# A change to a kernel

A Trainium2 kernel in raw Bass. Each change is traced through the code before it is run; then its result is given, and at the end why.

## The inputs

From the reference program:

~~~python
kernel_name = 'mk_prb_d4_jaxref_r8_6595e9'
~~~

The reference program's inputs, by name, type and shape:

~~~text
L0_attn_z: float32 [8, 256, 128]
L0_attn_wq: float32 [128, 64]
L0_attn_wk: float32 [128, 64]
L0_attn_wv: float32 [128, 64]
L0_attn_fcq_w: float32 [64, 1024]
L0_attn_fcq_b: float32 [1024]
L0_attn_fck_w: float32 [64, 1024]
L0_attn_fck_b: float32 [1024]
L0_attn_fcv_w: float32 [64, 1024]
L0_attn_fcv_b: float32 [1024]
L0_attn_fco_w: float32 [1024, 128]
L0_attn_fco_b: float32 [128]
L0_ffn_ln_g: float32 [128]
L0_ffn_ln_b: float32 [128]
L0_ffn_w_qkv_l: float32 [128, 1536]
L0_ffn_w_out_l: float32 [512, 128]
L0_ffn_null_q: float32 [128]
L0_ffn_rt_q: float32 [1, 128]
L0_ffn_rt_kv: float32 [1, 128]
L0_ffn_rms_g: float32 [128]
L0_ffn_w_q_h: float32 [128, 512]
L0_ffn_w_kv_h: float32 [128, 8, 128]
L0_ffn_null_kv: float32 [2, 8, 64]
L0_ffn_w_out_h: float32 [512, 128]
L1_attn_Wq: float32 [256, 128]
L1_attn_Wk: float32 [256, 128]
L1_attn_Wv: float32 [1024, 128]
L1_attn_Wk_enc: float32 [256, 128]
L1_attn_Wv_enc: float32 [1024, 128]
L1_attn_Wout: float32 [128, 1024]
L1_ffn_w_router: float32 [8, 128]
L1_ffn_w1: float32 [8, 128, 176]
L1_ffn_w2: float32 [8, 176, 128]
L1_ffn_w3: float32 [8, 128, 176]
L2_attn_w_qkv: float32 [384, 128]
L2_attn_w_proj: float32 [128, 128]
L2_attn_b_proj: float32 [128]
L2_ffn_Wr: float32 [128, 8]
L2_ffn_W1: float32 [8, 128, 512]
L2_ffn_W2: float32 [8, 512, 128]
L3_attn_W_in: float32 [512, 128]
L3_attn_conv_w: float32 [256, 1, 4]
L3_attn_conv_b: float32 [256]
L3_attn_W_x: float32 [33, 256]
L3_attn_A_log: float32 [256, 16]
L3_attn_D_param: float32 [256]
L3_attn_W_dt: float32 [256, 1]
L3_attn_b_dt: float32 [256]
L3_attn_W_out: float32 [128, 256]
L3_ffn_qweights: int32 [6, 128, 128]
L3_ffn_scales: float32 [6, 128, 8]
L3_ffn_biases: float32 [6, 128]
L3_ffn_lora_a: float32 [6, 32, 128]
L3_ffn_lora_b: float32 [6, 128, 32]
L3_ffn_ln_gamma: float32 [3, 128]
L3_ffn_ln_beta: float32 [3, 128]
~~~

## The kernel

This version passes the check below. Parts that the changes do not touch are left out, as marked.

~~~python
from contextlib import ExitStack, contextmanager
import numpy as np
import concourse.bass as bass
from concourse import mybir
F32 = mybir.dt.float32
I32 = mybir.dt.int32
BF16 = mybir.dt.bfloat16
ALU = mybir.AluOpType
ACT = mybir.ActivationFunctionType
AXX = mybir.AxisListType.X
BATCH, SEQ, DIM = 8, 256, 128
P = 128
TOKENS = BATCH * SEQ
TILES = TOKENS // P
SUB = SEQ // P
CHUNK = 512
CHUNKS = TOKENS // CHUNK
CT = CHUNK // P
LN_EPS = 1e-5
HEADS = 16
HD = 64
PAIRS = HEADS // 2
DESCENTS = 50
# ... lines 24 to 29 stand in the diff
L1_E, L1_H = 8, 176
L1_HC = L1_E * L1_H // P
L2_D = 8
L2_E, L2_F = 8, 512
L2_FC = L2_F // P
L3_IN, L3_N, L3_CONV = 256, 16, 4
# ... lines 36 to 43 left out
def signals(nc, *names):
    with ExitStack() as held:
        sems = {n: held.enter_context(nc.semaphore(n)) for n in names}
        yield Names(**sems)
        for s in sems.values():
            nc.sync.sem_clear(s)
        nc.all_engine_barrier()
class Steps:
    def __init__(self, engine, sem):
        self.engine, self.sem, self.n = engine, sem, 0
    def add(self, instruction):
        instruction.then_inc(self.sem, 1)
        self.n += 1
        return self.n
    def wait(self):
        self.engine.wait_ge(self.sem, self.n)
def bank(k, i):
    return k.psum[i]
def layer_norm_stage(nc, k, loads=(), first=None):
    with signals(nc, "x_loaded", "weights_loaded", "dve_step", "moments_ready", "rstd_ready", "tile_normed", "group_turned", "group_saved") as s:
        with nc.Block() as block:
            @block.sync
            def _(sp):
# ... lines 67 to 69 left out
                for dst, src in loads:
                    sp.dma_start(dst, src).then_inc(s.weights_loaded, 16)
# ... lines 72 to 74 left out
            def _(dve):
# ... lines 76 to 88 left out
                for t in range(TILES):
                    nc.vector.tensor_scalar(k.xn[:, t, :], k.x[:, t, :], k.moments[:, t, 0:1], k.rstd[:, t:t + 1],
                                            ALU.subtract, ALU.mult).then_inc(s.tile_normed, 1)
# ... lines 92 to 103 left out
            def _(act):
                act.wait_ge(s.moments_ready, 1)
                nc.scalar.activation(k.rstd[:, :], k.rstd[:, :], ACT.Sqrt).then_inc(s.rstd_ready, 1)
                for g in range(CHUNKS):
                    act.wait_ge(s.group_turned, g + 1)
                    nc.scalar.activation(k.xnT[:, CHUNK * g:CHUNK * (g + 1)], bank(k, g % 2)[:, :], ACT.Copy).then_inc(s.group_saved, 1)
def layer0_prepare_stage(nc, k, w):
    with signals(nc, "dve_step", "moments_ready", "factors_ready", "light_normed", "rms_normed", "turned", "saved", "logits_made", "logits_saved", "route_dve", "route_act",
                 "fused_made", "fused_saved", "nullw_made", "act_step", "pool_step", "scaled", "values_turned", "values_saved",
                 "folded", "folded_saved", "bias_made", "bias_summed", "bias_added", "mask_cast", "null_weighted") as s:
        with nc.Block() as block:
            @block.vector
            def _(dve):
# ... lines 117 to 133 left out
                for t in range(TILES):
                    if t >= 8:
                        dve.wait_ge(s.turned, (t - 8) // CT + 1)
                    nc.vector.tensor_scalar(k.norm8[:, t % 8, :], k.xn[:, t, :], k.moments[:, t, 0:1], k.rstd[:, t:t + 1],
                                            ALU.subtract, ALU.mult).then_inc(s.light_normed, 1)
# ... lines 139 to 145 left out
                nc.vector.reduce_sum(w.null_w[:, :], product.rearrange("p (h e) -> p h e", e=HD), AXX).then_inc(s.null_weighted, 1)
# ... lines 147 to 151 left out
                for j in range(2):
                    rows = slice(HD * j, HD * (j + 1))
                    nc.vector.tensor_copy(w.wo_folded[rows, :, :].rearrange("p o e -> p (o e)"),
                                          k.psum_all[rows, (2 - 2 * j) * CHUNK:(4 - 2 * j) * CHUNK]).then_inc(s.folded_saved, 1)
# ... lines 156 to 162 left out
                for i in range(1, DESCENTS - BATCH * DESCENTS_PER_SEQ):
                    step.wait()
                    descend_dve_first(nc, k).then_inc(s.route_dve, 1)
                    dve.wait_ge(s.route_act, i)
# ... lines 167 to 170 left out
            def _(act):
# ... lines 172 to 174 left out
                for g in range(2 * CHUNKS):
                    light = g < CHUNKS
                    act.wait_ge(s.turned, g + 1)
                    dst = (w.xlT if light else w.xrT)[:, CHUNK * (g % CHUNKS):CHUNK * (g % CHUNKS + 1)]
                    if light:
                        ins = nc.scalar.activation(dst, bank(k, g % 2)[:, :], ACT.Identity, scale=w.cols[:, 0:1], bias=w.cols[:, 1:2])
                    else:
                        ins = nc.scalar.activation(dst, bank(k, g % 2)[:, :], ACT.Copy, scale=w.cols[:, 2:3])
                    ins.then_inc(s.saved, 1)
                for i in range(4):
                    act.wait_ge(s.fused_made, i + 1)
                    nc.scalar.activation(w.fused[:, i // 2, CHUNK * (i % 2):CHUNK * (i % 2 + 1)], bank(k, 2 + i % 2)[:, :], ACT.Copy,
                                         scale=HD ** -0.5 if i < 2 else 1.0).then_inc(s.fused_saved, 1)
# ... lines 188 to 249 left out
def descend_dve_first(nc, k):
    return nc.vector.tensor_scalar(k.route_arg[:, :], k.logits[:, :], k.neg_a[:, :], k.floor_m[:, :], ALU.min, ALU.subtract)
def descend_dve_a(nc, k):
    return nc.vector.tensor_scalar(k.neg_a[:, :], k.route_log[:, :], k.floor_m[:, :], k.logk[:, :], ALU.add, ALU.subtract)
def descend_dve_m(nc, k):
    return nc.vector.tensor_scalar(k.floor_m[:, :], k.neg_a[:, :], k.logit_max[:, :], None, ALU.min)
PT_LAG, PV_LAG = 2, 3
PAIR_BUF, PAIR_TBUF = 3, 2
PBUF = 4
SEQS = BATCH
def attention_jobs(kind):
    before, at = [], [[] for _ in range(SEQS * HEADS + 6)]
# ... lines 262 to 283 left out
def softmax_attention_stage(nc, k, b, c):
    l0, ffn, l2 = c.kind == "l0", c.kind == "l0ffn", c.kind == "l2"
# ... lines 286 to 288 left out
    SB, TB, OB, JB = (0, 1), (3, 4), (5, 6), (7, 2)
    N = SEQS * HEADS
    before, at = attention_jobs(c.kind)
    order = before + [job for jobs in at for job in jobs]
# ... lines 293 to 297 left out
        what, _, i = job
        if what in ("null_probs", "output") or (ffn and what == "values" and i % 2):
# ... lines 300 to 307 left out
    def nulled(g):
        return ffn and g % HEADS >= PAIRS
# ... lines 310 to 315 left out
    with signals(nc, "x_copied", "job_made", "query_saved", "act_saved_job", "dve_saved_job", "head_keys", "scores_ready",
# ... lines 317 to 319 left out
        def wait_saved(engine, job):
            engine.wait_ge(s.act_saved_job if saver(job) == "act" else s.dve_saved_job, saved_count(job))
        def wait_made(engine, job):
            engine.wait_ge(s.job_made, number[job] + 1)
        with nc.Block() as block:
            @block.gpsimd
            def _(pool):
                def copy_inputs(q):
                    if q >= 2:
                        wait_made(pool, last_input_job(q - 2))
                    cols = bass.ds((b * SEQS + q) * SEQ, SEQ)
                    for i, src in enumerate((c.w.xlT, c.w.xrT) if ffn else (k.xnT,)):
                        nc.gpsimd.tensor_copy(k.xb[:, q % 2, i, :], src[:, cols]).then_inc(s.x_copied, 1)
# ... lines 333 to 453 left out
            def _(act):
                def do(job):
                    what, q, i = job
                    jb = job_bank(job)
                    if what == "pair":
                        wait_made(act, job)
                        nc.scalar.activation(k.queryT[:, i, :], jb[:, 0:SEQ], ACT.Identity, scale=HD ** -0.5, bias=c.qbias(i)).then_inc(s.query_saved, 1)
                    elif saver(job) == "act":
                        wait_made(act, job)
                        if what == "values":
                            act.wait_ge(s.weights_picked, 1)
                            ins = nc.scalar.activation(k.values[:, q % 2, i // 2, CHUNK:2 * CHUNK], jb[:, :], ACT.Copy, scale=k.route_b[:, 2, SUB * q + i // 2:SUB * q + i // 2 + 1])
                        elif what == "null_probs":
                            ins = nc.scalar.activation(k.null_probsT[0:8, :], jb[0:8, 0:SEQ], ACT.Copy)
                        elif ffn:
                            ins = nc.scalar.activation(k.yT[:, :, :].rearrange("p g n -> p (g n)"), jb[:, :], ACT.Copy)
                        else:
                            ins = nc.scalar.activation(k.yT[:, 0, :], jb[:, 0:SEQ], ACT.Identity, bias=c.obias)
                        ins.then_inc(s.act_saved_job, 1)
                def exponentials(g):
# ... lines 474 to 476 left out
                    for t in range(SUB):
                        src = k.masked_scores[:, g % 2, t, :] if masked(g) else k.psum[SB[g % 2]][:, SEQ * t:SEQ * (t + 1)]
# ... lines 479 to 484 left out
                def save_out(o):
                    act.wait_ge(s.values_weighed, per_out * (o + 1))
                    nc.scalar.activation(k.outT[:, o // outs % 2, o % outs, :], k.psum[OB[o % 2]][:, 0:SEQ], ACT.Copy).then_inc(s.out_saved, 1)
                def save_turned(g):
                    act.wait_ge(s.turned, g + 1)
                    if g >= 3:
                        act.wait_ge(s.values_weighed, g - 2)
                    nc.scalar.activation(k.probsT[:, g % 3, :, :].rearrange("p a n -> p (a n)"), k.psum[TB[g % 2]][:, :], ACT.Copy)\
                        .then_inc(s.act_turned, 1)
                def descend(i):
                    act.wait_ge(s.route_dve, i + 1)
                    nc.scalar.activation(k.route_exp[:, :], k.route_arg[:, :], ACT.Exp, accum_out=k.route_sum[:, :]).then_inc(s.act_step, 1)
                    act.wait_ge(s.act_step, i + 1)
                    nc.scalar.activation(k.route_log[:, :], k.route_sum[:, :], ACT.Ln).then_inc(s.route_act, 1)
# ... lines 499 to 513 left out
            def _(dve):
                step = Steps(dve, s.dve_step)
                def add_output(job):
                    _, q, _ = job
                    jb = job_bank(job)
                    tile = (b * SEQS + q) * SUB
                    rows = k.x[:, bass.ds(tile, SUB), :]
                    if not ffn:
                        return nc.vector.tensor_tensor(rows, rows, jb[:, 0:SEQ].rearrange("p (t n) -> p t n", t=SUB), ALU.add)
                    for t in range(SUB):
                        i = SUB * q + t
                        step.add(nc.vector.scalar_tensor_tensor(k.mix[:, t, :], jb[:, SEQ + P * t:SEQ + P * (t + 1)], k.route_b[:, 0, i:i + 1],
                                                                k.x[:, bass.ds(tile + t, 1), :].rearrange("p a n -> p (a n)"),
                                                                ALU.mult, ALU.add))
                    step.wait()
                    for t in range(SUB):
                        i = SUB * q + t
                        step.add(nc.vector.scalar_tensor_tensor(k.mix[:, t, :], c.w.null_q[:, :], k.route_b[:, 1, i:i + 1], k.mix[:, t, :],
                                                                ALU.mult, ALU.add))
                    step.wait()
                    return nc.vector.tensor_tensor(rows, k.mix[:, :, :], jb[:, 0:SEQ].rearrange("p (t n) -> p t n", t=SUB), ALU.add)
                def do(job):
# ... lines 536 to 540 left out
                    if what == "pair":
                        dve.wait_ge(s.query_saved, PAIRS * q + i + 1)
                        for j in range(2):
                            rows = slice(HD * j, HD * (j + 1))
                            dst, src = k.keys[rows, 2 * i + j, :], jb[rows, SEQ:2 * SEQ]
                            if l0:
                                ins = nc.vector.tensor_scalar(dst, src, c.w.kbias[rows, i:i + 1], None, ALU.add)
                            else:
                                ins = nc.vector.tensor_copy(dst, src)
                    elif what == "values":
                        t, half = i // 2, i % 2
                        dst = k.values[:, q % 2, t, CHUNK * half:CHUNK * (half + 1)]
                        if l0:
                            ins = nc.vector.tensor_tensor(dst, jb[:, :], c.w.vbias[:, CHUNK * half:CHUNK * (half + 1)], ALU.add)
                        else:
                            ins = nc.vector.tensor_copy(dst, jb[:, :])
                    elif what == "straight":
                        ins = nc.vector.tensor_tensor(k.rot[:, q % 2, :, :], jb[:, :].rearrange("p (i n) -> p i n", i=2), k.rot_cos[:, :, :], ALU.mult)
                    elif what == "swapped":
                        ins = nc.vector.tensor_tensor(k.rot2[:, :, :], jb[:, :].rearrange("p (i n) -> p i n", i=2), k.rot_sin[:, :, :], ALU.mult)
                        ins.then_inc(s.dve_saved_job, 1)
# ... lines 562 to 564 left out
                    elif what == "narrow_values":
                        ins = nc.vector.tensor_copy(c.w.padded_values[:, q % 2, :, :, 0:L2_D],
                                                    jb[:, 0:SEQ].rearrange("p (t h d) -> p t h d", t=SUB, d=L2_D))
                    else:
                        ins = add_output(job)
                    ins.then_inc(s.dve_saved_job, 1)
                def negmax(g):
# ... lines 572 to 574 left out
                    if masked(g):
                        n = PAIRS * (g // HEADS) + h + 1
                        if g >= 2:
                            dve.wait_ge(s.probs_ready, 2 * (g - 1))
# ... lines 579 to 581 left out
                    if not nulled(g):
                        nc.vector.reduce_max(k.negmax[:, h, :], sb, AXX, negate=True).then_inc(s.negmax_ready, 1)
                        return
                    p, j = h // 2, h % 2
                    if j == 0:
                        dve.wait_ge(s.null_scores, null_pairs(g))
                        nc.vector.tensor_copy(k.null_scores[:, p % 2, :], job_bank(("pair", g // HEADS, p))[:, 0:2 * SUB]).then_inc(s.null_taken, 1)
# ... lines 589 to 592 left out
                    nc.vector.scalar_tensor_tensor(k.negmax[:, h, :], null, -1.0, k.key_negmax[:, :], ALU.mult, ALU.min).then_inc(s.negmax_ready, 1)
                    dve.wait_ge(s.negmax_ready, g + 1)
                    nc.vector.tensor_tensor(k.null_arg[:, h - PAIRS, :], null, k.negmax[:, h, :], ALU.add).then_inc(s.null_args, 1)
                def reciprocal(g):
                    h = g % HEADS
                    dve.wait_ge(s.probs_ready, 2 * (g + 1))
# ... lines 599 to 611 left out
                def save_turned(g):
                    dve.wait_ge(s.turned, g + 1)
                    if g >= 3:
                        dve.wait_ge(s.values_weighed, g - 2)
                    nc.vector.tensor_copy(k.probsT[:, g % 3, :, :].rearrange("p a n -> p (a n)"), k.psum[TB[g % 2]][:, :]).then_inc(s.dve_turned, 1)
                def descend(i):
                    if i >= 1:
                        dve.wait_ge(s.route_act, i)
                        step.add(descend_dve_a(nc, k))
                        step.wait()
                        step.add(descend_dve_m(nc, k))
                        step.wait()
                    if i < SEQS * DESCENTS_PER_SEQ:
                        descend_dve_first(nc, k).then_inc(s.route_dve, 1)
                if ffn:
                    nc.vector.tensor_copy(k.route_b[:, :, :], k.route_w[:, :, bass.ds(b * SEQS * SUB, SEQS * SUB)]).then_inc(s.weights_picked, 1)
                    dve.wait_ge(s.weights_picked, 1)
                for job in before:
                    do(job)
                for g in steps:
                    for job in at[g - 1] if g else []:
                        do(job)
# ... lines 634 to 638 left out
                    if l0 and g % 2 == 0 and g // 2 <= SEQS * DESCENTS_PER_SEQ:
                        descend(g // 2)
                    if 0 <= g - PT_LAG < N and not by_act(g - PT_LAG):
                        save_turned(g - PT_LAG)
                for job in at[steps[-1]]:
                    do(job)
def pair_jobs(ffn):
    before, early, late = [], [[] for _ in range(SEQS * PAIRS + 4)], [[] for _ in range(SEQS * PAIRS + 4)]
    for q in range(SEQS):
        for p in range(PAIRS):
            u = PAIRS * q + p
            (before if u < 2 else early[u - 2]).append(("pair", q, p))
        values = [("values", q, i) for i in range(2 * SUB if ffn else 1)] + [("null_scores", q, 0)] * ffn
# ... lines 652 to 665 stand in the diff
    number = {job: i for i, job in enumerate(order)}
    inputs = 2 if ffn else 1
    jb = k.psum[JB]
    def by_act(job):
        what, _, i = job
        return what == "null_probs" or (what == "values" and ffn and i % 2 == 1)
# ... lines 672 to 689 stand in the diff
            engine.wait_ge(s.job_made, number[job] + 1)
# ... lines 691 to 702 stand in the diff
                    what, q, i = job
                    n = number[job]
                    if n >= 1:
                        wait_saved(pe, order[n - 1])
                    xb = k.xb[:, q % 2]
                    if what in ("pair", "values", "null_scores"):
                        pe.wait_ge(s.x_copied, inputs * (q + 1))
                    if what == "pair":
                        src = xb[:, 1 if ffn and i >= 4 else 0, :]
                        nc.tensor.matmul(jb[:, 0:SEQ], c.wq(i), src, start=True, stop=True)
                        last = nc.tensor.matmul(jb[:, SEQ:2 * SEQ], c.wk(i), src, start=True, stop=True)
                    elif what == "values" and ffn:
                        t, half = i // 2, i % 2
                        last = nc.tensor.matmul(jb[:, :], xb[:, half, P * t:P * (t + 1)], c.wv(half), start=True, stop=True)
                    elif what == "values":
                        for t in range(SUB):
                            last = nc.tensor.matmul(jb[:, HD * t:HD * (t + 1)], xb[:, 0, P * t:P * (t + 1)], c.w.wv[:, :], start=True, stop=True)
                    elif what == "null_scores":
                        for t in range(SUB):
                            last = nc.tensor.matmul(jb[:, PAIRS * t:PAIRS * (t + 1)], xb[:, 1, P * t:P * (t + 1)], c.w.null_w[:, :], start=True, stop=True)
                    elif what == "null_probs":
# ... lines 724 to 756 stand in the diff
                    pe.wait_ge(s.probs_normed, 2 * SUB * (u + 1))
                    for j in range(2):
                        if u >= 1:
                            pe.wait_ge(s.turned_saved, 2 * u - 1 + j)
                        for kt in range(SUB):
                            for t in range(SUB):
                                last = nc.tensor.transpose(k.psum[TA + j][:, SEQ * kt + P * t:SEQ * kt + P * (t + 1)],
                                                           k.probs[:, 2 * (u % PAIR_BUF) + j, t, P * kt:P * (kt + 1)], k.ident[:, :])
                        last.then_inc(s.turned, 1)
                def weigh_values(u):
                    q, p = u // PAIRS, u % PAIRS
                    pe.wait_ge(s.turned_saved, 2 * (u + 1))
                    if p == 0:
                        for i in range(2 * SUB - 2, 2 * SUB) if ffn else range(1):
                            wait_saved(pe, ("values", q, i))
                    if u >= 1:
                        pe.wait_ge(s.out_saved, u)
                    for kt in range(SUB):
                        for j in range(2):
# ... lines 776 to 781 stand in the diff
                    if u < U:
                        scores(u)
                    for job in early[u]:
# ... lines 785 to 790 stand in the diff
                        do(job)
            @block.scalar
            def _(act):
                def do(job):
                    what, q, i = job
                    if not by_act(job):
# ... lines 797 to 816 stand in the diff
                        nc.scalar.activation(k.null_exp[:, u % 2, :], k.null_arg[:, u % 2, :], ACT.Exp).then_inc(s.null_exps, 1)
                def save_turned(u):
                    if u >= PAIR_TBUF:
                        act.wait_ge(s.values_weighed, u - PAIR_TBUF + 1)
                    for j in range(2):
                        act.wait_ge(s.turned, 2 * u + j + 1)
                        nc.scalar.activation(k.probsT[:, 2 * (u % PAIR_TBUF) + j, :, :].rearrange("p a n -> p (a n)"), k.psum[TA + j][:, :], ACT.Copy)\
                            .then_inc(s.turned_saved, 1)
                def save_out(u):
# ... lines 826 to 868 stand in the diff
                        return
                    wait_made(dve, job)
                    if what == "pair":
                        pairs = [(k.queryT[:, i, :], 0), (k.keysT[:, i, :], 1)]
                        for dst, n in pairs:
                            src = jb[:, SEQ * n:SEQ * (n + 1)]
                            if ffn:
                                ins = nc.vector.tensor_copy(dst, src)
                            else:
                                ins = nc.vector.tensor_scalar(dst, src, c.w.qkbias[:, n, i:i + 1], None, ALU.add)
                    elif what == "values" and ffn:
# ... lines 880 to 889 stand in the diff
                    return k.null_scores[:, u // PAIRS % 2, :, h:h + 2].rearrange("p t j -> p j t")
                def four(a):
# ... lines 892 to 908 stand in the diff
                    if nulled(u):
                        n = nulled_count(u)
                        dve.wait_ge(s.null_exps, n)
                        nc.vector.tensor_tensor(k.pair_sum[:, u % 2, :], k.pair_sum[:, u % 2, :], k.null_exp[:, u % 2, :], ALU.add).then_inc(s.sums_ready, 1)
                        dve.wait_ge(s.sums_ready, n)
                    nc.vector.reciprocal(k.pair_recip[:, u % 2, :], k.pair_sum[:, u % 2, :]).then_inc(s.recip_ready, 1)
                    dve.wait_ge(s.recip_ready, u + 1)
                    for j in range(2):
                        for t in range(SUB):
                            piece = k.probs[:, 2 * (u % PAIR_BUF) + j, t, :]
                            i = SUB * j + t
                            nc.vector.tensor_scalar(piece, piece, k.pair_recip[:, u % 2, i:i + 1], None, ALU.mult).then_inc(s.probs_normed, 1)
                    if nulled(u):
                        if u % PAIRS == PAIRS // 2 and u >= PAIRS:
                            wait_made(dve, ("null_probs", u // PAIRS - 1, 0))
# ... lines 924 to 952 stand in the diff
            @block.vector
            def _(dve):
                step = Steps(dve, s.dve_step)
                step.add(nc.vector.tensor_scalar(k.logits[:, :], k.logits[:, :], k.neg_a[:, :], 0.0, ALU.subtract, ALU.min))
                step.wait()
                nc.vector.tensor_scalar(k.logits[:, :], k.logits[:, :], -103.0, None, ALU.max).then_inc(s.scored, 1)
                dve.wait_ge(s.exped, 1)
                step.add(nc.vector.tensor_scalar(k.route_arg[:, :], k.route_exp[:, :], -1.0, 1.0, ALU.mult, ALU.add))
                step.wait()
                nc.vector.tensor_tensor(k.route_arg[:, :], k.route_arg[:, :], k.route_exp[:, :], ALU.add).then_inc(s.weighted, 1)
# ... lines 963 to 967 left out
                for b in range(BATCH):
                    for t in range(SUB):
                        mine = k.route_cols[:, 0, t, b:b + 1]
                        i = SUB * b + t
                        if n >= 2:
                            dve.wait_ge(s.dve_step, step.n - 2)
# ... lines 974 to 981 left out
                selected = k.route_w[:, 0, :]
                step.add(nc.vector.tensor_scalar(selected, k.rank[:, 0, :], float(NQ), None, ALU.is_lt))
                step.add(nc.vector.tensor_scalar(k.route_w[:, 1, :], k.rank[:, 0, :], float(NQ), None, ALU.is_ge))
                step.wait()
                by_token = k.route_cols[:, 1, :, :].rearrange("p t r -> p r t")
                step.add(nc.vector.tensor_tensor(selected.rearrange("p (b t) -> p b t", t=SUB), selected.rearrange("p (b t) -> p b t", t=SUB),
                                                 by_token[:, 0:BATCH, :], ALU.mult))
                step.add(nc.vector.tensor_copy(k.route_w[:, 2, :].rearrange("p (b t) -> p b t", t=SUB), by_token[:, BATCH:2 * BATCH, :]))
            @block.scalar
            def _(act):
                act.wait_ge(s.scored, 1)
                nc.scalar.activation(k.route_exp[:, :], k.logits[:, :], ACT.Exp).then_inc(s.exped, 1)
            @block.sync
            def _(sp):
                sp.wait_ge(s.scored, 1)
                sp.dma_start(k.scratch, k.logits[0:BATCH, :]).then_inc(s.sent, 16)
# ... lines 998 to 1010 left out
def taylor_jobs():
    before, at = [], [[] for _ in range(SEQS * HEADS + 6)]
    for q in range(SEQS):
        g = HEADS * q
        first = [("query", q, 0), ("keys", q, 0), ("enc_keys", q, 0)]
        values = [("values", q, 0), ("values", q, 2), ("enc_values", q, 0)]
# ... lines 1017 to 1023 left out
        for i, job in enumerate([("values", q, 1), ("values", q, 3), ("enc_values", q, 1)]):
# ... lines 1025 to 1028 left out
def taylor_attention_stage(nc, k, b, w):
# ... lines 1030 to 1032 left out
    SB, EB, OB, JB = (0, 1), (2, 3), (4, 5), (6, 7)
    WIDE = SEQ + P
    N = SEQS * HEADS
    before, at = taylor_jobs()
    order = before + [job for jobs in at for job in jobs]
# ... lines 1038 to 1045 left out
    with signals(nc, "x_copied", "job_made", "act_saved_job", "dve_saved_job", "head_query", "scores_ready", "squared", "kernel_ready",
                 "sum_begun", "kernel_summed", "weighed", "dve_step", "out_saved") as s:
        def wait_saved(engine, job):
            engine.wait_ge(s.act_saved_job if saver(job) == "act" else s.dve_saved_job, saved_count(job))
        def wait_made(engine, job):
            engine.wait_ge(s.job_made, number[job] + 1)
        with nc.Block() as block:
            @block.gpsimd
            def _(pool):
                def copy_input(q):
                    if q >= 2:
                        wait_made(pool, ("enc_values", q - 2, 1))
                    nc.gpsimd.tensor_copy(k.xb[:, q % 2, 0, :], k.xnT[:, bass.ds((b * SEQS + q) * SEQ, SEQ)]).then_inc(s.x_copied, 1)
# ... lines 1059 to 1084 left out
            def _(pe):
                def do(job):
                    what, q, i = job
                    n = number[job]
                    if n >= 2:
                        wait_saved(pe, order[n - 2])
# ... lines 1091 to 1130 left out
                def weigh(g):
# ... lines 1132 to 1138 left out
                    rows, cols = slice(HD * (h % 2), HD * (h % 2 + 1)), slice(HD * h, HD * (h + 1))
                    ob = k.psum[OB[o % 2]]
                    A, E = w.kernel[:, g % ABUF, :], w.kernel_enc[:, g % ABUF, :]
# ... lines 1142 to 1157 left out
            def _(act):
                def do(job):
                    what, q, i = job
                    if saver(job) != "act":
                        return
                    wait_made(act, job)
                    jb = job_bank(job)
                    if what == "query":
                        dst, src = k.queryT[:, 2 * (q % 2):2 * (q % 2) + 2, :].rearrange("p c n -> p (c n)"), jb[:, :]
                    elif what == "values":
                        dst, src = k.values[:, q % 2, i // 2, CHUNK * (i % 2):CHUNK * (i % 2 + 1)], jb[:, :]
                    elif what == "enc_values":
                        dst, src = w.v_enc[0:L1_ENC, q % 2, CHUNK * i:CHUNK * (i + 1)], jb[0:L1_ENC, :]
                    else:
                        dst, src = k.yT[:, q % 2, :], jb[:, 0:SEQ]
                    nc.scalar.activation(dst, src, ACT.Copy).then_inc(s.act_saved_job, 1)
# ... lines 1174 to 1187 left out
            def _(dve):
                step = Steps(dve, s.dve_step)
                def do(job):
                    what, q, _ = job
                    if saver(job) != "dve":
                        return
                    wait_made(dve, job)
                    jb = job_bank(job)
                    if what == "keys":
                        ins = nc.vector.tensor_copy(w.kT[:, q % 2, :, :].rearrange("p c n -> p (c n)"), jb[:, :])
                    elif what == "enc_keys":
                        ins = nc.vector.tensor_copy(w.k_encT[:, q % 2, :, :].rearrange("p c n -> p (c n)"), jb[:, 0:2 * L1_ENC])
                    else:
                        rows = k.x[:, bass.ds((b * SEQS + q) * SUB, SUB), :]
                        ins = nc.vector.tensor_tensor(rows, rows, jb[:, 0:SEQ].rearrange("p (t n) -> p t n", t=SUB), ALU.add)
                    ins.then_inc(s.dve_saved_job, 1)
# ... lines 1204 to 1214 left out
                for g in steps:
                    if g < N:
                        dve.wait_ge(s.squared, 2 * (g + 1))
                        A, E = w.kernel[:, g % ABUF, :], w.kernel_enc[0:L1_ENC, g % ABUF, :]
# ... lines 1219 to 1225 left out
def gate_stage(nc, k, w_router, renormalise, zeros=(), picks=None):
    E = 8
# ... lines 1228 to 1306 left out
        last = nc.tensor.transpose(k.psum[7][:, P * j:P * (j + 1)], k.y_chunk[:, P * j:P * (j + 1)], k.ident[:, :])
# ... lines 1308 to 1310 left out
    rows = k.x[:, bass.ds(c * CT, CT), :]
# ... lines 1312 to 1398 left out
HALF = TOKENS // 2
# ... lines 1400 to 1710 left out
def layer3(nc, k, d):
    with ExitStack() as held:
        def sb(name, shape, dt=F32):
            return held.enter_context(nc.sbuf_tensor(name, shape, dt))
# ... lines 1715 to 1732 left out
        with ExitStack() as scan:
            def sc(name, shape):
                return scan.enter_context(nc.sbuf_tensor(name, shape, F32))
# ... lines 1736 to 1745 left out
def layer0(nc, k, d):
    with ExitStack() as held:
        def sb(name, shape):
            return held.enter_context(nc.sbuf_tensor(name, shape, F32))
# ... lines 1750 to 1756 left out
            null_out=sb("null_out", [P, P]), earlier=k.gate_cmp[:, 0:4, :, :].rearrange("p j t e -> p (j t e)").rearrange("p (t n) -> p t n", t=SUB), compare=k.masked_scores[:, :, :, :].rearrange("p i t n -> p (i t) n"),
# ... lines 1758 to 1778 left out
def layer1(nc, k, d):
    with ExitStack() as held:
        def sb(name, shape):
            return held.enter_context(nc.sbuf_tensor(name, shape, F32))
# ... lines 1783 to 1801 left out
def layer2(nc, k, d):
    with ExitStack() as held:
        def sb(name, shape):
            return held.enter_context(nc.sbuf_tensor(name, shape, F32))
# ... lines 1806 to 1827 left out
def build(nc, d, out, layers=4):
    with ExitStack() as held:
        def sb(name, shape, dt=F32):
            return held.enter_context(nc.sbuf_tensor(name, shape, dt))
        k = Names(
            dram=d, scratch=nc.dram_tensor("scratch", (BATCH, SEQ), F32, kind="Internal").ap(),
            psum_all=held.enter_context(nc.psum_tensor("psum_all", [P, 8 * CHUNK], F32)),
            x=sb("x", [P, TILES, P]), xn=sb("xn", [P, TILES, P]), xnT=sb("xnT", [P, TOKENS]), ident=sb("ident", [P, P]),
            stats=sb("stats", [P, TILES, 6]), moments=sb("moments", [P, TILES, 2]), rstd=sb("rstd", [P, TILES]), rms=sb("rms", [P, TILES]),
            logits=sb("logits", [16, SEQ]), logit_max=sb("logit_max", [16, 1]), neg_a=sb("neg_a", [16, 1]), floor_m=sb("floor_m", [16, 1]),
            logk=sb("logk", [16, 1]), route_arg=sb("route_arg", [16, SEQ]), route_exp=sb("route_exp", [16, SEQ]),
            route_sum=sb("route_sum", [16, 1]), route_log=sb("route_log", [16, 1]), route_cols=sb("route_cols", [P, 2, SUB, 16]),
            rank=sb("rank", [P, 2, TILES]), route_w=sb("route_w", [P, 3, TILES]), route_b=sb("route_b", [P, 3, SEQS * SUB]),
            window_rows=sb("window_rows", [P, P], BF16), window_cols=sb("window_cols", [P, SUB * SEQ], BF16), head16=sb("head16", [P, 8]), head8=sb("head8", [P, HEADS]),
# ... lines 1842 to 1845 left out
        k.psum = [k.psum_all[:, CHUNK * i:CHUNK * (i + 1)] for i in range(8)]
        with ExitStack() as attn:
            def sa(name, shape):
                return attn.enter_context(nc.sbuf_tensor(name, shape, F32))
# ... lines 1850 to 1908 left out
        rows = slice(HD * (h % 2), HD * (h % 2 + 1))
# ... lines 1910 to 1934 left out
    scale = np.array([L2_D ** -0.5, 1.0])[None, :, None]
# ... lines 1936 to 1954 left out
    wo = z((4, 32, 4, P), f)
# ... lines 1956 to 1991 left out
~~~

## The check

Each version is built for the chip and then run in the instruction-level simulator with its race detector on. The run must end, and the outputs must be finite and agree with the reference within bounds. A version can fail by a data race, a semaphore race, a deadlock, NaN or inf, wrong values, a read of memory that it has not written, or a refusal by the build. The simulator fills memory that was never written with NaN and refuses most reads of bytes that still belong to an earlier tile.

## Change 1, to the kernel above

~~~diff
--- before.py
+++ after.py
@@ -24,6 +24,7 @@
 NQ, NKV = 128, 256
 KQ, KKV = NQ * 9.0 / 8.0, NKV * 9.0 / 8.0
 DESCENTS_PER_SEQ = 6
+DESCENT_STEPS = BATCH * DESCENTS_PER_SEQ
 L1_FD = 16
 L1_ENC = 64
 L1_EPS = 1e-12
@@ -652,14 +653,13 @@
         for i, job in enumerate(values):
             (before if q == 0 else late[PAIRS * q - 5 + i]).append(job)
         if ffn:
-            late[PAIRS * (q + 1) + 2].append(("null_probs", q, 0))
-        late[PAIRS * (q + 1) + 3].append(("output", q, 0))
+            late[PAIRS * (q + 1) + 1].append(("null_probs", q, 0))
     return before, early, late
 def pair_attention_stage(nc, k, b, c):
     ffn = c.kind == "l0ffn"
     U = SEQS * PAIRS
-    T_AFTER, V_AFTER = 2, 3
-    TA, OB, JB = 4, 6, 7
+    T_AFTER, V_AFTER, O_AFTER = 2, 3, 4
+    YB, TA, OB, JB = 3, 4, 6, 7
     before, early, late = pair_jobs(ffn)
     steps = range(U + 4)
     order = before + [job for u in steps for job in early[u] + late[u]]
@@ -672,18 +672,20 @@
     def saved_count(job):
         return sum(by_act(j) == by_act(job) for j in order[:number[job] + 1])
     def last_input_job(q):
-        return [job for job in order if job[1] == q and not job[0] in ("null_probs", "output")][-1]
+        return [job for job in order if job[1] == q and job[0] != "null_probs"][-1]
     def masked(u):
         return ffn and u % PAIRS < PAIRS // 2
     def nulled(u):
         return ffn and u % PAIRS >= PAIRS // 2
     def nulled_count(u):
         return PAIRS // 2 * (u // PAIRS) + max(u % PAIRS - PAIRS // 2 + 1, 0)
-    def score_banks(u):
-        return k.psum_all[:, 2 * CHUNK * (u % 2):2 * CHUNK * (u % 2 + 1)]
+    def score_bank(u, j):
+        return ((0, 1), (0, 2), (1, 2))[u % 3][j]
+    def heads_in_turn(u):
+        return (1, 0) if u % 3 == 1 else (0, 1)
     with signals(nc, "x_copied", "job_made", "act_saved_job", "dve_saved_job", "scores_ready", "negmax_ready", "key_max_ready", "probs_ready", "null_args",
                  "null_exps", "sums_ready", "recip_ready", "null_weights", "probs_normed", "turned", "turned_saved", "values_weighed", "out_saved",
-                 "weights_picked", "route_dve", "route_act", "act_step", "dve_step") as s:
+                 "output_made", "output_added", "route_pool", "route_act", "act_step", "dve_step", "pool_step") as s:
         def wait_saved(engine, job):
             engine.wait_ge(s.act_saved_job if by_act(job) else s.dve_saved_job, saved_count(job))
         def wait_made(engine, job):
@@ -691,12 +693,33 @@
         with nc.Block() as block:
             @block.gpsimd
             def _(pool):
-                for q in range(SEQS):
+                step = Steps(pool, s.pool_step)
+                def copy_inputs(q):
                     if q >= 2:
                         wait_made(pool, last_input_job(q - 2))
-                    cols = bass.ds((b * SEQS + q) * SEQ, SEQ)
+                    cols = slice(q * SEQ, (q + 1) * SEQ)
                     for i, src in enumerate((c.w.xlT, c.w.xrT) if ffn else (k.xnT,)):
                         nc.gpsimd.tensor_copy(k.xb[:, q % 2, i, :], src[:, cols]).then_inc(s.x_copied, 1)
+                def descend(i):
+                    if i >= 1:
+                        pool.wait_ge(s.route_act, i)
+                        step.add(nc.gpsimd.tensor_scalar(k.neg_a[:, :], k.route_log[:, :], k.floor_m[:, :], k.logk[:, :], ALU.add, ALU.subtract))
+                        step.wait()
+                        step.add(nc.gpsimd.tensor_scalar(k.floor_m[:, :], k.neg_a[:, :], k.logit_max[:, :], None, ALU.min))
+                        step.wait()
+                    if i < DESCENT_STEPS:
+                        nc.gpsimd.tensor_scalar(k.route_arg[:, :], k.logits[:, :], k.neg_a[:, :], k.floor_m[:, :], ALU.min, ALU.subtract)\
+                            .then_inc(s.route_pool, 1)
+                copy_inputs(0)
+                copy_inputs(1)
+                for q in range(SEQS):
+                    if not ffn:
+                        for i in range(DESCENTS_PER_SEQ):
+                            descend(DESCENTS_PER_SEQ * q + i)
+                    if q + 2 < SEQS:
+                        copy_inputs(q + 2)
+                if not ffn:
+                    descend(DESCENT_STEPS)
             @block.tensor
             def _(pe):
                 def do(job):
@@ -724,33 +747,20 @@
                         pe.wait_ge(s.null_weights, PAIRS // 2 * (q + 1))
                         for t in range(SUB):
                             last = nc.tensor.transpose(jb[0:8, P * t:P * (t + 1)], k.null_probs[:, t, :], k.ident[:, :])
-                    else:
-                        pe.wait_ge(s.out_saved, PAIRS * (q + 1))
-                        if ffn:
-                            wait_saved(pe, ("null_probs", q, 0))
-                        for g, (o0, o1) in enumerate([(0, 4), (4, 8)] if ffn else [(0, PAIRS)]):
-                            for t in range(SUB):
-                                cols = slice(P * t, P * (t + 1))
-                                dst = jb[:, SEQ * g + P * t:SEQ * g + P * (t + 1)]
-                                for o in range(o0, o1):
-                                    last = nc.tensor.matmul(dst, k.outT[:, q % 2, o, cols], c.wo(o), start=(o == o0), stop=(o == o1 - 1 and g == 0))
-                                if g == 1:
-                                    last = nc.tensor.matmul(dst, k.null_probsT[:, cols], c.w.null_out[:, :], start=False, stop=True)
                     last.then_inc(s.job_made, 1)
                 def scores(u):
                     q, p = u // PAIRS, u % PAIRS
                     wait_saved(pe, ("pair", q, p))
-                    if u >= 2:
-                        pe.wait_ge(s.probs_ready, 2 * SUB * (u - 1))
-                    banks = score_banks(u)
+                    if u >= 1:
+                        pe.wait_ge(s.probs_ready, 2 * SUB * (u - 1) + SUB)
                     if masked(u):
                         for j in range(2):
                             rows = slice(HD * j, HD * (j + 1))
-                            nc.tensor.matmul(banks[:, CHUNK * j:CHUNK * (j + 1)], k.window_rows[rows, :], k.window_cols[rows, :], start=True, stop=False)
+                            nc.tensor.matmul(k.psum[score_bank(u, j)][:, :], k.window_rows[rows, :], k.window_cols[rows, :], start=True, stop=False)
                     for t in range(SUB):
                         for j in range(2):
                             rows = slice(HD * j, HD * (j + 1))
-                            last = nc.tensor.matmul(banks[:, CHUNK * j + SEQ * t:CHUNK * j + SEQ * (t + 1)], k.queryT[rows, p, P * t:P * (t + 1)],
+                            last = nc.tensor.matmul(k.psum[score_bank(u, j)][:, SEQ * t:SEQ * (t + 1)], k.queryT[rows, p, P * t:P * (t + 1)],
                                                     k.keysT[rows, p, :], start=not masked(u), stop=not masked(u) or t == SUB - 1)
                     last.then_inc(s.scores_ready, 1)
                 def turn(u):
@@ -776,6 +786,23 @@
                             last = nc.tensor.matmul(k.psum[OB][HD * j:HD * (j + 1), 0:SEQ], c.value(q, 2 * p + j, kt),
                                                     k.probsT[:, 2 * (u % PAIR_TBUF) + j, kt, :], start=(kt == 0), stop=(kt == SUB - 1))
                     last.then_inc(s.values_weighed, 1)
+                def add_to_output(u):
+                    q, p = u // PAIRS, u % PAIRS
+                    pe.wait_ge(s.out_saved, u + 1)
+                    if p == 0 and q >= 1:
+                        pe.wait_ge(s.output_added, q)
+                    at = SEQ if nulled(u) else 0
+                    for t in range(SUB):
+                        cols = slice(P * t, P * (t + 1))
+                        last = nc.tensor.matmul(k.psum[YB][:, at + P * t:at + P * (t + 1)], k.outT[:, q % 2, p, cols], c.wo(p), start=(p == 0 and t == 0),
+                                                stop=(p == PAIRS - 1 and t == SUB - 1 and not ffn))
+                    if ffn and p == PAIRS - 1:
+                        wait_saved(pe, ("null_probs", q, 0))
+                        for t in range(SUB):
+                            last = nc.tensor.matmul(k.psum[YB][:, SEQ + P * t:SEQ + P * (t + 1)], k.null_probsT[:, P * t:P * (t + 1)], c.w.null_out[:, :],
+                                                    start=False, stop=(t == SUB - 1))
+                    if p == PAIRS - 1:
+                        last.then_inc(s.output_made, 1)
                 for job in before:
                     do(job)
                 for u in steps:
@@ -785,6 +812,8 @@
                         do(job)
                     if 0 <= u - T_AFTER < U:
                         turn(u - T_AFTER)
+                    if 0 <= u - O_AFTER < U:
+                        add_to_output(u - O_AFTER)
                     if 0 <= u - V_AFTER < U:
                         weigh_values(u - V_AFTER)
                     for job in late[u]:
@@ -797,20 +826,19 @@
                         return
                     wait_made(act, job)
                     if what == "values":
-                        act.wait_ge(s.weights_picked, 1)
                         n = SUB * q + i // 2
-                        ins = nc.scalar.activation(k.values[:, q % 2, i // 2, CHUNK:2 * CHUNK], jb[:, :], ACT.Copy, scale=k.route_b[:, 2, n:n + 1])
+                        ins = nc.scalar.activation(k.values[:, q % 2, i // 2, CHUNK:2 * CHUNK], jb[:, :], ACT.Copy, scale=k.route_w[:, 2, n:n + 1])
                     else:
                         ins = nc.scalar.activation(k.null_probsT[0:8, :], jb[0:8, 0:SEQ], ACT.Copy)
                     ins.then_inc(s.act_saved_job, 1)
                 def exponentials(u):
-                    act.wait_ge(s.negmax_ready, u + 1)
                     if u >= PAIR_BUF:
                         act.wait_ge(s.turned, 2 * (u - PAIR_BUF + 1))
-                    for j in range(2):
+                    for n, j in enumerate(heads_in_turn(u)):
+                        act.wait_ge(s.negmax_ready, 2 * u + n + 1)
                         for t in range(SUB):
                             i = SUB * j + t
-                            nc.scalar.activation(k.probs[:, 2 * (u % PAIR_BUF) + j, t, :], score_banks(u)[:, CHUNK * j + SEQ * t:CHUNK * j + SEQ * (t + 1)],
+                            nc.scalar.activation(k.probs[:, 2 * (u % PAIR_BUF) + j, t, :], k.psum[score_bank(u, j)][:, SEQ * t:SEQ * (t + 1)],
                                                  ACT.Exp, bias=k.pair_negmax[:, u % 2, i:i + 1], accum_out=k.pair_sum[:, u % 2, i:i + 1]).then_inc(s.probs_ready, 1)
                     if nulled(u):
                         act.wait_ge(s.null_args, nulled_count(u))
@@ -826,43 +854,44 @@
                     act.wait_ge(s.values_weighed, u + 1)
                     nc.scalar.activation(k.outT[:, u // PAIRS % 2, u % PAIRS, :], k.psum[OB][:, 0:SEQ], ACT.Copy).then_inc(s.out_saved, 1)
                 def descend(i):
-                    act.wait_ge(s.route_dve, i + 1)
+                    act.wait_ge(s.route_pool, i + 1)
                     nc.scalar.activation(k.route_exp[:, :], k.route_arg[:, :], ACT.Exp, accum_out=k.route_sum[:, :]).then_inc(s.act_step, 1)
                     act.wait_ge(s.act_step, i + 1)
                     nc.scalar.activation(k.route_log[:, :], k.route_sum[:, :], ACT.Ln).then_inc(s.route_act, 1)
                 for job in before:
                     do(job)
                 for u in steps:
-                    if 0 <= u - V_AFTER < U:
-                        save_turned(u - V_AFTER)
                     if u < U:
                         exponentials(u)
+                    if 0 <= u - T_AFTER < U:
+                        save_turned(u - T_AFTER)
+                    if 0 <= u - V_AFTER < U:
+                        save_out(u - V_AFTER)
+                    if not ffn and u < DESCENT_STEPS:
+                        descend(u)
                     for job in early[u] + late[u]:
                         do(job)
-                    if not ffn and u < SEQS * DESCENTS_PER_SEQ:
-                        descend(u)
-                    if 0 <= u - V_AFTER < U:
-                        save_out(u - V_AFTER)
             @block.vector
             def _(dve):
                 step = Steps(dve, s.dve_step)
                 def add_output(q):
-                    tile = (b * SEQS + q) * SUB
-                    rows = k.x[:, bass.ds(tile, SUB), :]
+                    tile, yb = q * SUB, k.psum[YB]
+                    rows = k.x[:, tile:tile + SUB, :]
+                    dve.wait_ge(s.output_made, q + 1)
                     if not ffn:
-                        return nc.vector.tensor_tensor(rows, rows, jb[:, 0:SEQ].rearrange("p (t n) -> p t n", t=SUB), ALU.add)
+                        nc.vector.tensor_tensor(rows, rows, yb[:, 0:SEQ].rearrange("p (t n) -> p t n", t=SUB), ALU.add).then_inc(s.output_added, 1)
+                        return
                     for t in range(SUB):
                         i = SUB * q + t
-                        step.add(nc.vector.scalar_tensor_tensor(k.mix[:, t, :], jb[:, SEQ + P * t:SEQ + P * (t + 1)], k.route_b[:, 0, i:i + 1],
-                                                                k.x[:, bass.ds(tile + t, 1), :].rearrange("p a n -> p (a n)"),
-                                                                ALU.mult, ALU.add))
+                        step.add(nc.vector.scalar_tensor_tensor(k.mix[:, t, :], yb[:, SEQ + P * t:SEQ + P * (t + 1)], k.route_w[:, 0, i:i + 1],
+                                                                k.x[:, tile + t, :], ALU.mult, ALU.add))
                     step.wait()
                     for t in range(SUB):
                         i = SUB * q + t
-                        step.add(nc.vector.scalar_tensor_tensor(k.mix[:, t, :], c.w.null_q[:, :], k.route_b[:, 1, i:i + 1], k.mix[:, t, :],
+                        step.add(nc.vector.scalar_tensor_tensor(k.mix[:, t, :], c.w.null_q[:, :], k.route_w[:, 1, i:i + 1], k.mix[:, t, :],
                                                                 ALU.mult, ALU.add))
                     step.wait()
-                    return nc.vector.tensor_tensor(rows, k.mix[:, :, :], jb[:, 0:SEQ].rearrange("p (t n) -> p t n", t=SUB), ALU.add)
+                    nc.vector.tensor_tensor(rows, k.mix[:, :, :], yb[:, 0:SEQ].rearrange("p (t n) -> p t n", t=SUB), ALU.add).then_inc(s.output_added, 1)
                 def do(job):
                     what, q, i = job
                     if by_act(job):
@@ -880,10 +909,8 @@
                         ins = nc.vector.tensor_copy(k.values[:, q % 2, i // 2, 0:CHUNK], jb[:, :])
                     elif what == "values":
                         ins = nc.vector.tensor_copy(k.values[:, q % 2, :, 0:HD], jb[:, 0:SUB * HD].rearrange("p (t n) -> p t n", t=SUB))
-                    elif what == "null_scores":
+                    else:
                         ins = nc.vector.tensor_copy(k.null_scores[:, q % 2, :, :].rearrange("p t h -> p (t h)"), jb[:, 0:SUB * PAIRS])
-                    else:
-                        ins = add_output(q)
                     ins.then_inc(s.dve_saved_job, 1)
                 def null_of(u):
                     h = 2 * (u % PAIRS) - PAIRS
@@ -892,17 +919,20 @@
                     return a.rearrange("p (j t) -> p j t", j=2)
                 def negmax(u):
                     dve.wait_ge(s.scores_ready, u + 1)
-                    src = score_banks(u).rearrange("p (i n) -> p i n", n=SEQ)
+                    for j in heads_in_turn(u):
+                        src = k.psum[score_bank(u, j)][:, :].rearrange("p (t n) -> p t n", t=SUB)
+                        if not nulled(u):
+                            nc.vector.reduce_max(k.pair_negmax[:, u % 2, SUB * j:SUB * (j + 1)], src, AXX, negate=True).then_inc(s.negmax_ready, 1)
+                        else:
+                            nc.vector.reduce_max(k.key_negmax[:, SUB * j:SUB * (j + 1)], src, AXX, negate=True).then_inc(s.key_max_ready, 1)
                     if not nulled(u):
-                        nc.vector.reduce_max(k.pair_negmax[:, u % 2, :], src, AXX, negate=True).then_inc(s.negmax_ready, 1)
                         return
                     n = nulled_count(u)
-                    nc.vector.reduce_max(k.key_negmax[:, :], src, AXX, negate=True).then_inc(s.key_max_ready, 1)
                     wait_saved(dve, ("null_scores", u // PAIRS, 0))
-                    dve.wait_ge(s.key_max_ready, n)
+                    dve.wait_ge(s.key_max_ready, 2 * n)
                     nc.vector.scalar_tensor_tensor(four(k.pair_negmax[:, u % 2, :]), null_of(u), -1.0, four(k.key_negmax[:, :]), ALU.mult, ALU.min)\
-                        .then_inc(s.negmax_ready, 1)
-                    dve.wait_ge(s.negmax_ready, u + 1)
+                        .then_inc(s.negmax_ready, 2)
+                    dve.wait_ge(s.negmax_ready, 2 * (u + 1))
                     nc.vector.tensor_tensor(four(k.null_arg[:, u % 2, :]), null_of(u), four(k.pair_negmax[:, u % 2, :]), ALU.add).then_inc(s.null_args, 1)
                 def normalise(u):
                     dve.wait_ge(s.probs_ready, 2 * SUB * (u + 1))
@@ -924,29 +954,19 @@
                         h = 2 * (u % PAIRS) - PAIRS
                         nc.vector.tensor_tensor(k.null_probs[:, :, h:h + 2].rearrange("p t j -> p j t"), four(k.null_exp[:, u % 2, :]),
                                                 four(k.pair_recip[:, u % 2, :]), ALU.mult).then_inc(s.null_weights, 1)
-                def descend(i):
-                    if i >= 1:
-                        dve.wait_ge(s.route_act, i)
-                        step.add(descend_dve_a(nc, k))
-                        step.wait()
-                        step.add(descend_dve_m(nc, k))
-                        step.wait()
-                    if i < SEQS * DESCENTS_PER_SEQ:
-                        descend_dve_first(nc, k).then_inc(s.route_dve, 1)
-                if ffn:
-                    nc.vector.tensor_copy(k.route_b[:, :, :], k.route_w[:, :, bass.ds(b * SEQS * SUB, SEQS * SUB)]).then_inc(s.weights_picked, 1)
-                    dve.wait_ge(s.weights_picked, 1)
                 for job in before:
                     do(job)
                 for u in steps:
                     if u < U:
                         negmax(u)
+                    for job in early[u]:
+                        do(job)
+                    if u >= O_AFTER and (u - O_AFTER) % PAIRS == PAIRS - 1:
+                        add_output((u - O_AFTER) // PAIRS)
                     if 1 <= u <= U:
                         normalise(u - 1)
-                    for job in early[u] + late[u]:
+                    for job in late[u]:
                         do(job)
-                    if not ffn and u <= SEQS * DESCENTS_PER_SEQ:
-                        descend(u)
 def route_stage(nc, k, w):
     with signals(nc, "dve_step", "scored", "exped", "weighted", "sent", "spread", "turned", "cols_saved") as s:
         with nc.Block() as block:
~~~

### Trace

1. Diff in order.
 - `DESCENT_STEPS` = 8 × 6 = 48.
 - `pair_jobs`: `null_probs` moves to `late[8(q+1)+1]`, and the `output` job goes.
 - `YB` = bank 3, `O_AFTER` = 4. `score_bank` uses banks 0 to 2 in place of 0 to 3.
 - Semaphores: `route_dve` and `weights_picked` go; `output_made`, `output_added`, `route_pool` and `pool_step` come.
 - Pool: input copies become `copy_inputs`, interleaved with `descend` on `neg_a`, `floor_m`, `route_arg`.
 - PE: the `scores` wait changes, `add_to_output` accumulates in bank 3.
 - ACT: `exponentials` waits per head; the step order becomes exponentials, save_turned, save_out, descend, jobs. `route_w` replaces `route_b`.
 - DVE: `negmax` goes per head, `negmax_ready` counts 2 per unit, `add_output` is separate, descents leave.

2. Score banks: can `scores(u)` overwrite a live bank?
 - u=0 uses banks 0,1 and finishes head 0 (bank 0) first. u=1 waits for `probs_ready` 2 and writes banks 0,2: free.
 - u=1 takes head 1 (bank 2) first. u=2 waits for 6 and writes 1,2: bank 1 was done at count 4, bank 2 at 6.
 - u=2 takes head 0 (bank 1) first. u=3 waits for 10 and writes 0,1: bank 0 was done at 8, bank 1 at 10.
 - The cycle has length 3 and the last trip, u=63, is as u=0. The DVE maximum of a head comes before its exponentials through `negmax_ready`, so `probs_ready` covers both readers.

3. `negmax_ready`: a plain unit adds 1 per head, and ACT waits for `2 * u + n + 1`. A nulled unit adds 2 in one instruction, so both waits are met after it. The counts agree. The Trainium skill's overview lists compute semaphores as incrementing by 1; no printed line shows an increment of 2 refused, so this remains a small doubt. `key_max_ready` waits for 2n, with two increments per nulled unit: consistent.

4. Bank 3: the first matmul of a sequence (p=0, t=0) has `start`. The Trainium skill's PSUM page says this clears the bits of the whole bank, after which other columns overwrite first and accumulate later. The columns `at` = 0 or 256 are disjoint groups, so this is the sound idiom. The next sequence waits `output_added >= q`. `add_output(q)` waits `output_made`, and follows the last matmul of the group. `null_probs` for q is made at step 8q+9; `add_to_output(8q+7)` runs in step 8q+11, after it.

5. `outT` slot q%2 is rewritten at sequence q+2, while PE used it for q. `save_out(8(q+2))` waits `values_weighed`, which PE issues after `add_to_output` of far earlier units; matmuls complete in program order, which closes it.

6. Descent data on Pool: `neg_a`, then `step.wait()`, `floor_m`, then `step.wait()`, then `route_arg` with `route_pool`. ACT reads `route_arg`, waits `act_step`, writes `route_log`, increments `route_act`. Pool step i waits `route_act >= i`. All operands lie in SBUF, so Pool may reach them. The data chain is ordered.

7. Queue order on Pool against ACT. Pool's program for the non-ffn kind is: copies 0 and 1; descents 0–5; copy 2; descents 6–11; copy 3; descents 12–17; copy 4; descents 18–23; and so on. `copy_inputs(q)` begins with `wait_made(pool, last_input_job(q - 2))`. ACT step u runs `descend(u)`, which waits `route_pool >= u + 1`. Does ACT ever need a descent that sits behind a copy that needs a later ACT step?

8. The last input job of sequence q is `("pair", q, 7)`, unit 8q+7, placed in `early[8q+5]`; the values sit earlier, at `late[8q-5]`. So copy 2 waits on PE step 5, copy 3 on step 13, copy 4 on step 21, copy 5 on step 29.

9. First trip, copy 2: ACT at u=6 waits on descent 6, behind copy 2, behind PE step 5. PE step 5 needs `scores(5)`, that is `probs_ready` 18 from unit 4, already passed. It clears.

10. Copy 3: ACT at u=12 waits on descent 12, behind copy 3, behind PE `early[13]`. `scores(13)` needs 4·12+2 = 50, from unit 12. ACT has issued `exponentials(12)` before `descend(12)`, so it is met. PE step 12 needs `out_saved` 9 and `turned_saved` 20 and 21 at most for the turns and weighing, from ACT step 11 and earlier. It clears, with no slack.

11. Copy 4: ACT at u=18 issues `exponentials(18)`, `save_turned(16)`, `save_out(15)`, then `descend(18)` waits `route_pool >= 19`. Pool has issued descents 0–17, which give 18 increments, and stands at `copy_inputs(4)`, waiting for `("pair", 2, 7)` in `early[21]`. PE does `scores(19)` with 4·18+2 = 74, available from unit 18. `scores(20)` then waits for 4·19+2 = 78, which needs the first head of unit 19. Only 76 exist, and `exponentials(19)` is behind `descend(18)` on ACT.

12. Could another path release it? The job is issued by PE only in step 21, and PE is in program order, so it cannot pass `scores(20)`. ACT's queue is strict FIFO by the Trainium skill's account, so `exponentials(19)` cannot pass. Pool's `wait_made` stands before descent 18 in its own stream. The cycle is ACT → Pool → PE → ACT. The removed arrangement kept descents on DVE, so Pool's copies never held them back.

13. Is that branch run? The cycle needs `not ffn`. The calling lines are left out; the stage carries non-ffn operands (`c.w.qkbias`, `c.w.wv`) and `layer0_prepare_stage` still leaves most descents (50 − 48) to the attention stage.

14. Remaining places: `route_w[:, :, n]` is written by an earlier stage behind the barrier. Tokens `q * SEQ` equal the old index with b = 0, and 8·256 = 2048 leaves no other b.

15. Forecast: banks, counts and the accumulation hold. The fault is the wait cycle at ACT step 18, certain on every schedule once the non-ffn stage runs, so the run should stop in a deadlock. The lesser doubts are the increment of 2 and the unseen call.

Verdict before the run: it deadlocks (chance of passing: 7 in 100).

### Result

The version deadlocked.

~~~text
DeadlockException: Deadlock detected!
simulate(): machine quiescent with 48 timeline(s) still parked — deadlock:
  core 0 I-1414: parked on SemWait { wait: SyncWait { sync_type: semaphore, id: 141, ant_name: Some("probs_ready"), wait_mode: sem_ge_imm, wait_value: Some(78), wait_reg: None }, receive_overhead_ns: 29 }
  core 0 I-3123: parked on SemWait { wait: SyncWait { sync_type: semaphore, id: 154, ant_name: Some("route_pool"), wait_mode: sem_ge_imm, wait_value: Some(19), wait_reg: None }, receive_overhead_ns: 8 }
  core 0 I-4162: parked on SemWait { wait: SyncWait { sync_type: semaphore, id: 138, ant_name: Some("scores_ready"), wait_mode: sem_ge_imm, wait_value: Some(21), wait_reg: None }, receive_overhead_ns: 7 }
[cut]
~~~

## Trying a fix

Step 11 found it: `probs_ready` 78 is PE's `scores(20)`, `route_pool` 19 is ACT's `descend(18)`, and `scores_ready` 21 is DVE's `negmax(20)`. The message is cut before any Pool line. Pool must issue descents at `PAIRS` per sequence before each later copy.

~~~diff
--- before.py
+++ after.py
@@ -715,6 +715,6 @@
                 for q in range(SEQS):
                     if not ffn:
-                        for i in range(DESCENTS_PER_SEQ):
-                            descend(DESCENTS_PER_SEQ * q + i)
+                        for i in range(PAIRS * q, min(PAIRS * (q + 1), DESCENT_STEPS)):
+                            descend(i)
                     if q + 2 < SEQS:
                         copy_inputs(q + 2)
~~~

Copy c now follows 8c-8 descents. Its awaited pair job, in PE step 8c-11, needs ACT only through the first head of unit 8c-12. PE first needs copy c in step 8c-5, while the descents ahead of it need ACT only through step 8c-10. Six sequences give exactly 48 descents, and the final call remains. The risk is a race or accumulation fault that the deadlock hid; the recounted banks and buffers show none. Chance of passing: 87 in 100.

The patched version passed the check.

The pass confirms that the deadlock is gone and that the banks, buffers and accumulation raise no failure in the check; the patched version was not run on a chip. It does not prove each margin in the forecast. The patch cures the order: descents stay on Pool, and only later input copies sit behind more of them. The try's "must" is too strong: copy c needs at least 8c-12 descents ahead of it, and `PAIRS` per sequence is one spacing that gives them. The printed parts of the other stages' Pool copies hold no descents.

## Why change 1 failed

The deciding rule is in the code: each engine's stream runs in program order, so a producer must not stand behind a copy whose wait can be met only after the consumer has passed its own wait for that producer. Before the change DVE issued one descent per unit, apart from Pool's copies. These semaphore waits can never be met, so a chip would be expected to hang too (not run).

The trace in hindsight. Steps 11 and 12 decided it, and their counts recount correctly.

Step 10 is false in "`turned_saved` 20 and 21 at most": in PE step 12, `turn(10)` waits for 2 × 10 − 1 + j, which is 19 and 20, and `weigh_values(9)` waits for 20. The conclusion there stands.

Step 13 is false in "leaves most descents (50 − 48)": that difference is 2, while the attention stage takes 48. Its callers are left out, but the `route_pool` wait in the message settles that the non-ffn branch ran.

The increment of 2 doubted in step 3 remains in the patched version. Only the ffn branch has it and that call is not printed, so the pass shows that the build and simulator accept it only if that branch is called. The trace named no second fault, and the run of the patched version showed none.

To carry over. When work moves onto another engine's in-order stream between blocking waits, compare how many items that stream produces before each wait with how many the consumer needs before that wait can be met, for several groups: here six per group against eight first failed at copy 4, the third copy that waits.
